# Two schedule changes in a fused attention and MLP kernel: upper halves of the first batch's attention-value products issued early, and the last batch's second MLP half finished tile by tile in separate PSUM banks

A Trainium2 kernel in raw Bass, reviewed for correctness before it was run.

## The reference

~~~python
import numpy as np
import jax
import jax.numpy as jnp
def _softmax(x, axis=-1):
    return jax.nn.softmax(x, axis=axis)
def _gelu(x):
    return jax.nn.gelu(x, approximate=True)
def _silu(x):
    return jax.nn.silu(x)
def _sigmoid(x):
    return jax.nn.sigmoid(x)
def _layernorm(x, axis=-1, eps=1e-05):
    m = jnp.mean(x, axis=axis, keepdims=True)
    v = jnp.var(x, axis=axis, keepdims=True)
    return (x - m) / jnp.sqrt(v + eps)
def _scatter_add(tgt, idx, src, axis=0):
    return tgt.at[idx].add(src)
def _segment_sum(src, seg, n):
    return jax.ops.segment_sum(src, seg, n)
kernel_name = 'mk_adaln_d1_jaxref_r4_e0b12a'
def setup_inputs(seed: int=0):
    np.random.seed(seed)
    _w = jnp.asarray
    def _L0_attn_setup():
        import jax, jax.numpy as jnp
        import numpy as np
        key = jax.random.key(seed)
        k1, k2, k3 = jax.random.split(key, 3)
        N, S, D = (8, 512, 256)
        x = jax.random.normal(k1, (N, S, D), dtype=jnp.float32)
        std = np.sqrt(2.0 / D).astype(np.float32)
        w_lhs = jax.random.normal(k2, (1, 1, D), dtype=jnp.float32) * std
        w_rhs = jax.random.normal(k3, (1, 1, D), dtype=jnp.float32) * std
        return {'x': x, 'w_lhs': w_lhs, 'w_rhs': w_rhs}
    _L0_attn_in = _L0_attn_setup()
    def _L0_ffn_setup():
        import jax, jax.numpy as jnp
        import numpy as np
        HIDDEN = 256
        INTER = 1024
        key = jax.random.key(seed)
        k1, k2, k3, k4, k5 = jax.random.split(key, 5)
        hidden_states = jax.random.normal(k1, (4, 512, HIDDEN), dtype=jnp.float32)
        W1 = jax.random.normal(k2, (HIDDEN, INTER), dtype=jnp.float32) * (1.0 / np.sqrt(HIDDEN))
        b1 = jax.random.normal(k3, (INTER,), dtype=jnp.float32) * 0.02
        W2 = jax.random.normal(k4, (INTER, HIDDEN), dtype=jnp.float32) * (1.0 / np.sqrt(INTER))
        b2 = jax.random.normal(k5, (HIDDEN,), dtype=jnp.float32) * 0.02
        return {'hidden_states': hidden_states, 'W1': W1, 'b1': b1, 'W2': W2, 'b2': b2}
    _L0_ffn_in = _L0_ffn_setup()
    _L0_c = _w((lambda *s: np.random.randn(*s).astype(np.float32) * 0.05)(8, 256))
    _L0_wmod = _w((lambda *s: np.random.randn(*s).astype(np.float32) * 0.05)(256, 6 * 256) * 256 ** (-0.5))
    _d = {'L0_attn_x': _L0_attn_in['x'], 'L0_attn_w_lhs': _L0_attn_in['w_lhs'], 'L0_attn_w_rhs': _L0_attn_in['w_rhs'], 'L0_ffn_W1': _L0_ffn_in['W1'], 'L0_ffn_b1': _L0_ffn_in['b1'], 'L0_ffn_W2': _L0_ffn_in['W2'], 'L0_ffn_b2': _L0_ffn_in['b2'], 'L0_c': _L0_c, 'L0_wmod': _L0_wmod}
    _x0 = _d['L0_attn_x']
    _d['L0_attn_x'] = jax.random.normal(jax.random.fold_in(jax.random.key(seed), 1), (8, 1024, 256), dtype=_x0.dtype)
    del _x0
    return _d
def reference(L0_attn_x, L0_attn_w_lhs, L0_attn_w_rhs, L0_ffn_W1, L0_ffn_b1, L0_ffn_W2, L0_ffn_b2, L0_c, L0_wmod):
    def _L0_attn_ref(x, w_lhs, w_rhs):
        import jax, jax.numpy as jnp
        import numpy as np
        lhs = x * w_lhs
        rhs = x * w_rhs
        scores = jnp.einsum('nsd,ntd->nst', lhs, rhs)
        attn = jax.nn.softmax(scores, axis=2)
        return jnp.einsum('nst,ntd->nsd', attn, x)
    def _L0_ffn_ref(hidden_states, W1, b1, W2, b2):
        import jax, jax.numpy as jnp
        import numpy as np
        HIDDEN = 256
        INTER = 1024
        h = jax.nn.relu(jnp.einsum('bsh,hi->bsi', hidden_states, W1) + b1)
        return jnp.einsum('bsi,ih->bsh', h, W2) + b2
    x = L0_attn_x
    mod = (_silu(L0_c) @ L0_wmod).reshape(L0_c.shape[0], 6, 1, -1)
    sa, ca, ga, sb, cb, gb = (mod[:, 0], mod[:, 1], mod[:, 2], mod[:, 3], mod[:, 4], mod[:, 5])
    ga = (2 * (ga >= 0) - 1) * jnp.maximum(jnp.abs(ga), 0.25)
    gb = (2 * (gb >= 0) - 1) * jnp.maximum(jnp.abs(gb), 0.25)
    h = _layernorm(x, axis=-1) * (1 + ca) + sa
    x = x + ga * _L0_attn_ref(h, L0_attn_w_lhs, L0_attn_w_rhs)
    h = _layernorm(x, axis=-1) * (1 + cb) + sb
    x = x + gb * _L0_ffn_ref(h, L0_ffn_W1, L0_ffn_b1, L0_ffn_W2, L0_ffn_b2)
    return x
_drawn_inputs = setup_inputs
def setup_inputs(seed=0):
    import zlib
    import numpy as np
    out = dict(_drawn_inputs(seed))
    spreads = {}
    factors = {'L0_attn_w_lhs': 8.0, 'L0_attn_w_rhs': 8.0, 'L0_ffn_b1': 8.0, 'L0_ffn_b2': 8.0}
    for name, (base, spread) in spreads.items():
        noise = np.random.default_rng([zlib.crc32(name.encode()), seed]).standard_normal(out[name].shape)
        drawn = base * np.exp(spread * noise) if base else spread * noise
        out[name] = jnp.asarray(drawn.astype(out[name].dtype))
    for name, factor in factors.items():
        out[name] = (out[name] * factor).astype(out[name].dtype)
    return out
~~~

## The kernel before

This version passed the check below.

Parts that the change does not touch are left out, as marked.

~~~python
from contextlib import ExitStack
import concourse.bass as bass
from concourse import mybir
F32 = mybir.dt.float32
F32R = mybir.dt.float32r
ALU = mybir.AluOpType
ACT = mybir.ActivationFunctionType
AX = mybir.AxisListType
P = 128
EPS = 1e-5
BEFORE_STEPS = {
    "pe": """
        MA.0+ T0.0+ MF.1+ MF.0+ T0.1+ SA.0+
    """,
    "act": """
        MA.0+ T0.0+ T0.1+
    """,
    "dve": """
        L1.0+ SI.0+ N0.0+ L1.1+ T0.0+ N0.1+ T0.1+
    """,
    "pool": """
        L1.0+ N0.0+ L1.1+ N0.1+
    """,
    "sp": """
    """,
}
FIRST_STEPS = {
    "pe": """
        SC.0 MF.2 MF.3 SC.1 MD.0 SC.2 SC.3 SC.4 MB.0 SC.5 SC.6 SC.7 AV.0 MB.1 AV.1 AV.2 AV.3 AV.4 AV.5 AV.6
        TP.0 WR.0 AV.7
    """,
    "act": """
        WS.0 EU.0 EX.0 EU.1 EU.2 EX.1 EU.3 L1.0+ EX.2 TH.0+ EX.3 EX.4 EX.5 EX.6 TH.1+ MC.0 EX.7 T2.0
    """,
    "dve": """
        SC.0 MF.0 L1.0+ SC.1 GA.0 SC.2 BH.0+ SC.3 SC.4 SU.0 SU.1 SC.5 SU.2 SC.6 SC.7 SU.3 SB.0 SB.1 SB.2
        SB.3 L1.1+ AV.0 SB.4 SB.5 AV.1 BH.1+ AV.2 SB.6 AV.3 TH.0+ AV.4 SB.7 AV.5 XG.0 TH.1+ AV.6 AV.7 T2.0
        XG.1 VO.0
    """,
    "pool": """
        L1.0+ N1.0+ WS.0 XC.0 XC.1 L1.1+ XC.2 N1.1+ XC.3 L2.0 N2.0 L2.1
    """,
    "sp": """
        AM.0 GB.0 SH.0+ RH.0+ XT.1+ SH.1+ RH.1+ X0.0+
    """,
}
SECOND_STEPS = {
    "pe": """
# ... lines 49 to 71 left out
STEPS = {
# ... lines 73 to 96 left out
LAST_STEPS = {
# ... lines 98 to 110 left out
    """,
    "pool": """
        N2.1- F.0- F.1- XC.0 F.2- F.3- XC.1 F.4- F.5- F.6- XC.2 F.7- F.8- XC.3 F.9- F.10- F.11- L2.0 N2.0
        F.12- F.13- F.14- F.15- L2.1
    """,
    "sp": """
        AM.0 SW.0 SR.0 GA.0- S2.1- X1.0 SW.1 R2.1- SR.1 S2.0 GB.0 O0.0- R2.0 O1.0- O1.1-
    """,
}
AFTER_STEPS = {
    "pe": """
        F.0- F.1- F.2- F.3- F.4- F.5- G.0- G.1- G.2- G.3- G.4- F.6- G.5- F.7- F.8- G.6- F.9- G.7- F.10-
        F.11- G.8- F.12- F.13- G.9- G.10- F.14- G.11- G.12- F.15- G.13- G.14- G.15-
    """,
    "act": """
        F.0- F.1- F.2- F.3- F.4- F.5- T2.1- F.6- F.7- F.8- F.9- F.10- F.11- F.12- F.13- F.14- F.15-
    """,
    "dve": """
        B2.1- XG.2- XG.3- T2.1- OUT.0- OUT.1-
    """,
    "pool": """
        N2.1- F.0- F.1- F.2- F.3- F.4- F.5- F.6- F.7- F.8- F.9- F.10- F.11- F.12- F.13- F.14- F.15-
    """,
    "sp": """
        GA.0- S2.1- R2.1- O0.0- O1.0- O1.1-
    """,
}
class Phase:
    def __init__(self, orders, which, turn_base):
        suffixes = {"-": "prev", "+": "next"}
        self.steps = {}
        for engine, order in orders.items():
            self.steps[engine] = []
            for step in order.split():
                if suffixes.get(step[-1], "this") in which:
                    kind, number = step.rstrip("+-").split(".")
                    self.steps[engine].append((kind, int(number)))
# ... lines 148 to 152 left out
def phases(NB):
    made = {}
    def add(name, which, turn_base, steps):
        made[name] = Phase(steps, which, turn_base)
        return len(made[name].turns)
# ... lines 158 to 165 left out
def block_kernel(nc, x, w_lhs, w_rhs, W1, b1, W2, b2, cT, wmod, out):
    NB, ROWS, D = x.shape
    FF = W1.shape[1]
    T = ROWS // P
    DK = D // P
    FT = FF // P
    HR = ROWS // 2
    HT = T // 2
    QP = 32
    Q = P // QP
    RING = 3
    VW = D + 2
    VP = D + 4
    assert T == 8 and DK == 2 and FT == 8 and HR == 512 and NB >= 4
    NF = 2 * FT
    first_col = [P * j for j in range(T)]
    first_col[3], first_col[7] = 2 * P, 6 * P
    PH = phases(NB)
    x_rows = x.rearrange("b (h t p) d -> b h p t d", p=P, h=2)
    out_rows = out.rearrange("b (h t p) d -> b h p t d", p=P, h=2)
    mod_rows = nc.dram_tensor("mod_rows", [NB, 4, D], F32, kind="Internal").ap()
    score_blocks = nc.dram_tensor("score_blocks", [2, P, Q * 2 * P], F32, kind="Internal").ap()
    block_rows = nc.dram_tensor("block_rows", [P, D * HT], F32, kind="Internal").ap()
    with ExitStack() as ctx:
        sb = lambda name, shape, dt=F32: ctx.enter_context(nc.sbuf_tensor(name, shape, dt))
        psum = lambda name, shape: ctx.enter_context(nc.psum_tensor(name, shape, F32))
        sem = lambda name: ctx.enter_context(nc.semaphore(name))
# ... lines 193 to 200 left out
        S = sb("S", [P, T, ROWS])
        with nc.sbuf_tensor("W1_sb", [P, DK, FF], F32) as W1_sb, nc.sbuf_tensor("W2_sb", [P, FT, D], F32) as W2_sb:
            pass
        with nc.sbuf_tensor("stage", [P, 2, Q, HT, 2, QP], F32) as stage, nc.sbuf_tensor("between", [P, 2, T, P], F32), \
                nc.sbuf_tensor("lower", [P, 2, Q, HT, 2, QP], F32) as lower:
            pass
        Phi, Plo = sb("Phi", [P, RING, T, P], F32R), sb("Plo", [P, RING, T, P], F32R)
        with nc.sbuf_tensor("L_first", [P, DK, ROWS], F32) as L_first, nc.sbuf_tensor("R_first", [P, DK, ROWS], F32) as R_first:
# ... lines 209 to 211 left out
        with nc.sbuf_tensor("V_unsplit", [P, T, 2 * VP], F32) as V_unsplit:
            V_first = V_unsplit[:, :, VP:VP + VW]
        V = sb("V", [P, T, 2 * VP], F32R)
# ... lines 215 to 241 left out
        row_cols = hid[:, 0, 256:256 + NB * 4 * DK]
        by_batch = hid[0:NB * 4 * DK, 0, 384:384 + P]
        score = [psum("score0", [P, ROWS]), psum("score1", [P, ROWS])]
        col = [psum("col0", [P, HR]), psum("col1", [P, HR])]
        acc = psum("acc", [P, 2, 2, D])
        mod_a_ps = score[1][:, 0:2 * DK * NB]
        mod_b_ps = acc[:, 0, 0, 0:4 * DK * NB]
        by_batch_ps = acc[0:NB * 4 * DK, 1, 0, 0:P]
        max_ps = score[1]
        featT_ps = [[col[0][:], col[1][:]], [score[1][:, 0:HR], score[1][:, HR:ROWS]]]
        first_max = [col[0], col[1]]
        first_turn = [score[1][:, 0:HR], score[1][:, HR:ROWS]]
        av_ps = [score[0][:, 0:VW], score[0][:, HR:HR + VW]]
        c_in, scale_in, bias_in = sem("c_in"), sem("scale_in"), sem("bias_in")
        wmod_a_in, wmod_b_in, w_in = sem("wmod_a_in"), sem("wmod_b_in"), sem("w_in")
        mods_stored = sem("mods_stored")
        ln1_in = sem("ln1_in")
        x_in = [sem("x_in0"), sem("x_in1")]
        attn_mod_in, gb_b2_in, gb_in = sem("attn_mod_in"), sem("gb_b2_in"), sem("gb_in")
        stored = [sem("stored0"), sem("stored1")]
        passed = sem("passed")
        const_ready, pool_const = sem("const_ready"), sem("pool_const")
        silu_step, sig_step = sem("silu_step"), sem("sig_step")
        modT_mm, mod_mm, mod_step = sem("modT_mm"), sem("mod_mm"), sem("mod_step")
        row_cols_ready = sem("row_cols_ready")
# ... lines 267 to 276 left out
        mod_l_ready, mod_r_ready = sem("mod_l_ready"), sem("mod_r_ready")
        av_done, av_read, inv_ready = sem("av_done"), sem("av_read"), sem("inv_ready")
        av_scaled, x2_stats, x2_mv = sem("av_scaled"), sem("x2_stats"), sem("x2_mv")
        xc_done, xg_done = sem("xc_done"), sem("xg_done")
        ln1_stats, ln1_mv, ln1_eps, ln1_rstd, ln1_done = sem("ln1_stats"), sem("ln1_mv"), sem("ln1_eps"), sem("ln1_rstd"), sem("ln1_done")
        ln2_eps, ln2_rstd, ln2_done = sem("ln2_eps"), sem("ln2_rstd"), sem("ln2_done")
        v_mean, v_ln, v_hi, v_done = sem("v_mean"), sem("v_ln"), sem("v_hi"), sem("v_done")
        col_done, col_read = sem("col_done"), sem("col_read")
        mod_a_ready, mod_b_ready = sem("mod_a_ready"), sem("mod_b_ready")
        feat_hi, feat_done = sem("feat_hi"), sem("feat_done")
        hid_hi_done, hid_lo_done = sem("hid_hi_done"), sem("hid_lo_done")
        acc_first_done, acc_done, acc_mul, out_done = sem("acc_first_done"), sem("acc_done"), sem("acc_mul"), sem("out_done")
        def wait(eng, semaphore, value):
            if not (isinstance(value, int) and value <= 0):
                eng.wait_ge(semaphore, value)
        def wait_apart(eng, semaphore, value):
            eng.wait_ge(semaphore, value)
            eng.sem_inc(passed, 1)
        def over_batches(eng, part):
            part(-1, PH["before"])
            part(0, PH["first"])
            part(1, PH["second"])
            with eng.Fori(2, NB - 1) as b:
                part(b, PH["middle"])
            part(NB - 1, PH["last"])
# ... lines 302 to 304 left out
        def _(sp):
# ... lines 306 to 325 left out
            def load_turned(turn, without_dma):
                sp.wait_ge(blocks_stored, 16 * (turn - without_dma) + 16)
                for q in range(Q):
                    cols = slice(q * DK * P, (q + 1) * DK * P)
                    sp.dma_start(blocks[q * QP:(q + 1) * QP, :].rearrange("a (i f) -> a i f", i=Q),
                                 block_rows[:, cols].rearrange("(i a) f -> a i f", a=QP)).then_inc(turned, 16)
            def part(b, ph):
                f = b - 1
                for kind, n in ph.steps["sp"]:
                    if kind == "AM":
                        if ph is PH["second"]:
                            sp.wait_ge(av_read, T)
                        else:
                            wait(sp, xc_done, T // 2 * b)
                        sp.dma_start(attn_mod[:].rearrange("p a d -> p (a d)"),
                                     mod_rows[b, 0:2, :].rearrange("a d -> (a d)").partition_broadcast(P)).then_inc(attn_mod_in, 16)
                    elif kind == "GA":
                        sp.dma_start(gb_all[:], mod_rows[f, 2, :].partition_broadcast(P)).then_inc(gb_in, 16)
                    elif kind == "GB":
                        sp.dma_start(gb_b2[:], mod_rows[b, 3, :].partition_broadcast(P)).then_inc(gb_b2_in, 16)
# ... lines 346 to 361 left out
                    elif kind == "XT":
                        sp.wait_ge(blocks_done, ph.turn(b, "TH", 0) + 1 if n == 1 else ph.turn(b, "T2", 1) + 1)
                        sp.dma_start(ln_t[:], x_rows[b + 1, n]).then_inc(ln1_in, 16)
                    elif kind == "X1":
                        sp.wait_ge(xg_done, T // 2 * b)
                        sp.dma_start(x_cur[:, HT:T, :], x_rows[b, 1]).then_inc(x_in[1], 16)
                    elif kind == "X0":
                        sp.wait_ge(xg_done, T // 2 * b + 2)
                        if ph is PH["first"]:
                            sp.wait_ge(ln2_done, 1)
                        sp.dma_start(x_cur[:, 0:HT, :], x_rows[b + 1, 0]).then_inc(x_in[0], 16)
                    elif kind == "O0":
                        sp.wait_ge(out_done, 4 * f + 2)
                        sp.dma_start(out_rows[f, 0], x_mlp[:, 0:HT, :]).then_inc(stored[0], 16)
                    elif kind == "O1":
                        sp.wait_ge(out_done, 4 * f + 3 + n)
                        sp.dma_start(out_rows[f, 1][:, 2 * n:2 * n + 2, :],
                                     x_mlp[:, HT + 2 * n:HT + 2 * n + 2, :]).then_inc(stored[1], 16)
            part(0, PH["first"])
            part(1, PH["second"])
            with sp.Fori(2, NB - 1) as b:
                part(b, PH["middle"])
            part(NB - 1, PH["last"])
            part(NB, PH["after"])
            sp.wait_ge(stored[0], 16 * NB)
            sp.wait_ge(stored[1], 32 * NB + 16)
        @block.tensor
        def _(pe):
            def wmod_part(kk, m, start, width):
                staged, at = (wmod_a, m * D) if m < 2 else (wmod_b, (m - 2) * D)
                return staged[:, kk, at + start:at + start + width]
            def keep_busy(count):
                for _ in range(count):
                    nc.tensor.matmul(score[0][:, 0:P], ident[:], ident[:], start=True, stop=True)
            def modulation_by_feature(part, modT, spare):
                for k in range(DK):
                    for kk in range(DK):
                        last = nc.tensor.matmul(modT[:, k * NB:(k + 1) * NB], wmod_part(kk, part, k * P, P), siluT[:, kk, :],
                                                start=(kk == 0), stop=(kk == DK - 1))
                    keep_busy(spare)
                return last
            def part(b, ph):
                f = b - 1
                def second_layer(i):
                    slot, it = i % RING, i % FT
                    pe.wait_ge(hid_hi_done, NF * f + i + 1)
                    if i == 0:
                        pe.wait_ge(xg_done, T // 2 * f + T // 2)
                    elif it == 0:
                        pe.wait_ge(out_done, 4 * f + 2)
                    for tiles in [range(HT)] if it < FT - 1 else [range(0, 2), range(2, HT)]:
                        for t in tiles:
                            o, hi = acc[:, t // 2, t % 2, :], hid_hi[:, slot, t * P:(t + 1) * P]
                            nc.tensor.matmul(o, hi, W2hi[:, it, :], start=(it == 0 and t % 2 == 0), stop=False, skip_group_check=True)
                            nc.tensor.matmul(o, hi, W2lo[:, it, :], start=False, stop=False, skip_group_check=True)
                        if tiles[0] == 0:
                            pe.wait_ge(hid_lo_done, NF * f + i + 1)
                        for t in tiles:
                            o, lo = acc[:, t // 2, t % 2, :], hid_lo[:, slot, t * P:(t + 1) * P]
                            last = nc.tensor.matmul(o, lo, W2hi[:, it, :], start=False, stop=(it == FT - 1), skip_group_check=True)
                        if tiles[-1] == 1:
                            last.then_inc(acc_first_done, 1)
                    last.then_inc(acc_done, 1)
                for kind, n in ph.steps["pe"]:
                    if kind == "SC":
                        if ph is PH["first"] and n == 0:
                            pe.wait_ge(l_ready, 2 * DK)
                            pe.wait_ge(r_ready, 2 * DK)
                        elif n == 0:
                            pe.wait_ge(feat_done, DK * (ph.turn_base(b) - 1))
                            pe.wait_ge(av_read, T * b - 1)
                        elif ph is PH["first"] and n == 1:
                            pe.wait_ge(modT_ready, 2)
# ... lines 435 to 438 left out
                        else:
                            pe.wait_ge(scores_read, T * b + n - 1)
                        at = first_col[n]
                        left = 0 if n < HT or ph is PH["first"] else HR
                        for lo_col in range(left, ROWS, HR):
# ... lines 444 to 449 left out
                            if n == 0 and lo_col == HR:
                                wait(pe, av_read, T * b)
                            o = score[n % 2][:, start_col:lo_col + HR]
                            tile, cols = slice(n * P, (n + 1) * P), slice(start_col, lo_col + HR)
# ... lines 454 to 460 left out
                        for i in range(left // P, at // P):
                            if i == at // P - 1:
                                pe.wait_ge(scores_read, T * b + i + 1)
                            last = nc.tensor.transpose(score[n % 2][:, i * P:(i + 1) * P], S[:, i, n * P:(n + 1) * P], ident[:])
                        last.then_inc(scores_done, 1)
                    elif kind == "F":
                        half, it = n // FT, n % FT
                        if it == 0:
                            pe.wait_ge(feat_done, DK * (ph.turn_base(b) + half))
                        pe.wait_ge(col_read, NF * f + n + 1)
                        tile, cols = slice(it * P, (it + 1) * P), slice(half * HR, (half + 1) * HR)
                        for kk in range(DK):
                            nc.tensor.matmul(col[n % 2][:], W1hi[:, kk, tile], h2hi[:, kk, cols], start=(kk == 0), stop=False)
                            nc.tensor.matmul(col[n % 2][:], W1hi[:, kk, tile], h2lo[:, kk, cols], start=False, stop=False)
                            last = nc.tensor.matmul(col[n % 2][:], W1lo[:, kk, tile], h2hi[:, kk, cols], start=False, stop=(kk == DK - 1))
                        last.then_inc(col_done, 1)
                    elif kind == "G":
                        second_layer(n)
                    elif kind == "MA":
                        pe.wait_ge(pool_const, 2)
                        keep_busy(20)
                        pe.wait_ge(silu_step, 1)
                        pe.wait_ge(wmod_a_in, 16)
                        for at, m in enumerate((1, 0)):
                            last = modulation_by_feature(m, mod_a_ps[:, at * DK * NB:(at + 1) * DK * NB], 1)
                        last.then_inc(modT_mm, 1)
                        keep_busy(2)
                    elif kind == "T0":
                        pe.wait_ge(v_first[n], HT)
                        if n == 1:
                            pe.wait_ge(modT_ready, 2)
# ... lines 492 to 505 left out
                    elif kind == "MD":
                        pe.wait_ge(row_cols_ready, 1)
                        nc.tensor.transpose(by_batch_ps, row_cols, ident[:]).then_inc(mod_mm, 1)
                    elif kind == "WR":
                        pe.wait_ge(w_ready, 2)
                    elif kind == "MB":
                        pe.wait_ge(scores_read, T * b + HT * (n + 1))
                        if ph is not PH["first"] and n == 1:
                            pe.wait_ge(max_ready, b)
                        for j in range(n * HT, (n + 1) * HT):
                            o = max_ps[:, j * P:(j + 1) * P]
                            if ph is PH["first"]:
                                o = first_max[n][:, j % HT * P:(j % HT + 1) * P]
                            last = nc.tensor.transpose(o, row_max[:, j:j + 1].broadcast_to([P, P]), ident[:])
                        last.then_inc(max_done, 1)
                    elif kind == "TP":
                        pe.wait_ge(ln2_done, 1)
                        for kk in range(DK):
                            for t in range(HT):
                                last = nc.tensor.transpose(first_turn[kk][:, t * P:(t + 1) * P], ln_t[:, t, kk * P:(kk + 1) * P], ident[:])
                            last.then_inc(featT_done if kk == 0 else blocks_done, 1)
                    elif kind == "AV":
                        if n >= 2:
                            pe.wait_ge(av_read, T * b + n - 1)
                        slot, o = n % RING, av_ps[n % 2]
                        if ph is PH["first"]:
                            if n == 0:
                                pe.wait_ge(scores_read, T - 1)
                            if n < HT:
                                pe.wait_ge(exp_upper, n + 1)
                            for t in range(T):
                                if t == (HT if n < HT else 0):
                                    pe.wait_ge(exp_done, n + 1)
                                last = nc.tensor.matmul(o, S[:, t, n * P:(n + 1) * P], V_first[:, t, :], start=(t == 0), stop=(t == T - 1))
                            last.then_inc(av_done, 1)
                            continue
                        pe.wait_ge(phi_done, T * (b - 1) + n + 1)
                        if n == 0:
                            pe.wait_ge(v_done, 2 * b)
                        for t in range(T):
                            nc.tensor.matmul(o, Phi[:, slot, t, :], V[:, t, 0:VW], start=(t == 0), stop=False)
                            nc.tensor.matmul(o[:, 0:D], Phi[:, slot, t, :], V[:, t, VP:VP + D], start=False, stop=False)
                        pe.wait_ge(plo_done, T * (b - 1) + n + 1)
# ... lines 549 to 553 left out
        def _(act):
# ... lines 555 to 557 left out
            def part(b, ph):
                f = b - 1
                for kind, n in ph.steps["act"]:
                    if kind == "F":
                        act.wait_ge(col_done, NF * f + n + 1)
                        if n >= 2:
                            act.wait_ge(hid_lo_done, NF * f + n - 1)
                        nc.scalar.activation(hid[:, n % 2, :], col[n % 2][:], ACT.Relu, bias=b1T[:, n % FT:n % FT + 1]).then_inc(col_read, 1)
                        act.wait_ge(col_read, NF * f + n + 3)
                        if n >= RING:
                            act.wait_ge(acc_done, NF * f + n - RING + 1)
                        nc.scalar.activation(hid_hi[:, n % RING, :], hid[:, n % 2, :], ACT.Copy).then_inc(hid_hi_done, 1)
                    elif kind in ("TH", "T2"):
                        mod = mod_a if kind == "TH" else mod_b
# ... lines 572 to 577 left out
                        if not by_tensor:
                            act.wait_ge(turned, 16 * Q * (turn if ph is PH["first"] else turn - 1) + 16 * Q)
                        for kk in range(DK):
                            wait(act, feat_done, DK * turn + kk - 1)
# ... lines 582 to 588 left out
                            if kind == "TH":
                                if n == 0 and kk == 0:
                                    act.wait_ge(scores_done, T * b + T)
                                nc.scalar.activation(Lhi[:, kk, cols], featT[:, kk, :], ACT.Copy, scale=wl[:, kk:kk + 1])
                                nc.scalar.activation(Rhi[:, kk, cols], featT[:, kk, :], ACT.Copy, scale=wr[:, kk:kk + 1]).then_inc(feat_hi, 1)
                            else:
                                nc.scalar.activation(h2hi[:, kk, cols], featT[:, kk, :], ACT.Copy).then_inc(feat_hi, 1)
                    elif kind == "WS":
                        act.wait_ge(bias_in, 32)
                        act.wait_ge(w_in, 32)
                        nc.scalar.activation(W1hi[:], W1_sb[:], ACT.Copy).then_inc(w_hi_ready, 1)
                        nc.scalar.activation(W2hi[:], W2_sb[:], ACT.Copy).then_inc(w_hi_ready, 1)
                    elif kind == "L1" and n == 0:
                        nc.scalar.activation(mod_a[:], mod_cols[:, b + 1, 0:2 * DK], ACT.Copy).then_inc(mod_a_ready, 1)
# ... lines 603 to 652 left out
        def _(dve):
            V_ = nc.vector
# ... lines 655 to 687 left out
            def part(b, ph):
                f = b - 1
                for kind, n in ph.steps["dve"]:
# ... lines 691 to 739 left out
                    elif kind == "AV":
# ... lines 741 to 744 left out
                        if ph is PH["first"]:
                            if n == 0:
                                dve.wait_ge(attn_mod_in, 16)
                            V_.scalar_tensor_tensor(product, product, inv_sum[:], attn_mod[:, 0, :], ALU.mult, ALU.mult).then_inc(av_scaled, 1)
                            dve.wait_ge(av_scaled, e)
                        dve.wait_ge(xc_done, T // 2 * b + n // 2 + 1)
                        if ph is PH["first"]:
                            V_.tensor_tensor(x_cur[:, n, :], product, x_cur[:, n, :], ALU.add).then_inc(av_read, 1)
                        else:
                            V_.scalar_tensor_tensor(x_cur[:, n, :], product, inv_sum[:], x_cur[:, n, :], ALU.mult, ALU.add).then_inc(av_read, 1)
                        dve.wait_ge(av_read, e)
                        V_.bn_stats(stats[:, n % HT, :], x_cur[:, n, :]).then_inc(x2_stats, 1)
                        wait_apart(dve, x2_stats, e)
# ... lines 758 to 781 left out
                    elif kind == "N0":
                        dve.wait_ge(ln1_rstd, n + 1)
                        for i in range(n * HT, n * HT + 2):
                            V_.tensor_scalar(V_first[:, i, 0:D], x_cur[:, i, :], nm1[:, i:i + 1], rs1[:, i:i + 1], ALU.add, ALU.mult).then_inc(v_first[n], 1)
                    elif kind == "T0":
                        cols = slice(n * HR, (n + 1) * HR)
                        if n == 0:
                            dve.wait_ge(modT_ready, 2)
                            dve.wait_ge(scale_in, 32)
                            V_.tensor_tensor(mod_r[:].rearrange("p (n k) -> p n k", k=DK), mod_cols[:, 0, 0:2 * DK].rearrange("p (n k) -> p n k", k=DK),
                                             wr[:].unsqueeze(1).broadcast_to([P, 2, DK]), ALU.mult).then_inc(mod_r_ready, 1)
                            dve.wait_ge(mod_r_ready, 1)
                        for kk in (1, 0):
# ... lines 795 to 797 left out
                            V_.tensor_scalar(R_first[:, kk, cols], featT_ps[n][kk], mod_r[:, kk:kk + 1], mod_r[:, DK + kk:DK + kk + 1],
                                             ALU.mult, ALU.add).then_inc(r_ready, 1)
                    elif kind == "V":
                        tiles = slice(n * HT, (n + 1) * HT)
                        dve.wait_ge(v_hi, 2 * b + n - 1)
                        V_.tensor_tensor(V[:, tiles, 0:D], ln_v[:], V[:, tiles, VP:VP + D].bitcast(F32), ALU.subtract).then_inc(v_done, 1)
                    elif kind in ("BH", "B2"):
                        if kind == "BH":
# ... lines 806 to 814 left out
                    elif kind in ("TH", "T2"):
                        turn, cols = ph.turn(b, kind, n), slice(n * HR, (n + 1) * HR)
                        for kk in range(DK):
                            dve.wait_ge(feat_hi, DK * turn + kk + 1)
                            if kind == "TH":
                                V_.scalar_tensor_tensor(Llo[:, kk, cols], featT[:, kk, :], wl[:, kk:kk + 1],
                                                        Lhi[:, kk, cols].bitcast(F32), ALU.mult, ALU.subtract)
                                V_.scalar_tensor_tensor(Rlo[:, kk, cols], featT[:, kk, :], wr[:, kk:kk + 1],
                                                        Rhi[:, kk, cols].bitcast(F32), ALU.mult, ALU.subtract).then_inc(feat_done, 1)
                            else:
                                V_.tensor_tensor(h2lo[:, kk, cols], featT[:, kk, :], h2hi[:, kk, cols].bitcast(F32),
                                                 ALU.subtract).then_inc(feat_done, 1)
                    elif kind == "OUT":
                        if n == 0:
                            dve.wait_ge(gb_in, 16 * b)
                            dve.wait_ge(xg_done, T // 2 * b)
                        for a in range(2):
                            if a == 0:
                                dve.wait_ge(acc_first_done, 2 * f + n + 1)
                            else:
                                dve.wait_ge(acc_done, NF * f + FT * (n + 1))
                            V_.tensor_tensor(acc[:, a, :, :], acc[:, a, :, :], gb_all[:].unsqueeze(1).broadcast_to([P, 2, D]),
                                             ALU.mult).then_inc(acc_mul, 1)
                            tiles = slice(n * HT + 2 * a, n * HT + 2 * a + 2)
                            dve.wait_ge(acc_mul, 4 * f + 2 * n + a + 1)
                            V_.tensor_tensor(x_mlp[:, tiles, :], acc[:, a, :, :], x_mlp[:, tiles, :], ALU.add).then_inc(out_done, 1)
                    elif kind == "VL":
                        if n == 0:
                            dve.wait_ge(attn_mod_in, 16 * (b + 1))
                        for t in range(HT):
                            i = n * HT + t
                            dve.wait_ge(v_mean, HT * (2 * b + n - 2) + t + 1)
                            V_.scalar_tensor_tensor(ln_v[:, t, :], ln_v[:, t, :], rs1[:, i:i + 1], attn_mod[:, 0, :], ALU.mult, ALU.mult).then_inc(v_ln, 1)
                    elif kind == "VO":
                        for half in range(2):
                            V_.memset(V[:, :, half * VP + D:half * VP + D + 1].bitcast(F32), 1.0)
                            V_.memset(V[:, :, half * VP + D + 1:half * VP + VW].bitcast(F32), 0.0)
                    elif kind == "XG":
                        batch = b if n < 2 else f
                        if n in (0, 2):
                            wait(dve, stored[n // 2], 16 * batch if n == 0 else 32 * batch + 16)
                            dve.wait_ge(gb_b2_in, 16 * (batch + 1))
                        V_.tensor_tensor(x_mlp[:, 2 * n:2 * n + 2, :], x_cur[:, 2 * n:2 * n + 2, :],
                                        gb_b2[:].unsqueeze(1).broadcast_to([P, 2, D]), ALU.add).then_inc(xg_done, 1)
            over_batches(dve, part)
        @block.gpsimd
        def _(pool):
            G = nc.gpsimd
            G.memset(ident[:], 0.0).then_inc(pool_const, 1)
            pool.wait_ge(pool_const, 1)
            G.affine_select(out=ident[:], in_=ident[:], compare_op=ALU.not_equal, fill=1.0, base=0,
                            pattern=[[-1, P]], channel_multiplier=1).then_inc(pool_const, 1)
            pool.wait_ge(const_ready, 1)
            def statistics(mv, nm, rs, h, eps_done, rstd_done, count):
                tiles = slice(h * HT, (h + 1) * HT)
                G.tensor_scalar(nm[:, tiles], mv[:, tiles, 0], -1.0, 0.0, ALU.mult, ALU.add)
                G.tensor_scalar(var_eps[:], mv[:, tiles, 1], 1.0, EPS, ALU.mult, ALU.add).then_inc(eps_done, 1)
                pool.wait_ge(eps_done, count)
                G.tensor_tensor(rs[:, tiles], var_eps[:], half_power[:], ALU.pow).then_inc(rstd_done, 1)
            def normalise(out_tiles, in_tiles, nm, rs, h, rstd_done, count, done):
                wait_apart(pool, rstd_done, count)
                for t in range(HT):
                    i = h * HT + t
                    last = G.tensor_scalar(out_tiles[:, t, :], in_tiles[:, t, :], nm[:, i:i + 1], rs[:, i:i + 1], ALU.add, ALU.mult)
                last.then_inc(done, 1)
            def part(b, ph):
                f = b - 1
                for kind, n in ph.steps["pool"]:
                    if kind == "F":
                        pool.wait_ge(hid_hi_done, NF * f + n + 1)
                        G.tensor_tensor(hid_lo[:, n % RING, :], hid[:, n % 2, :], hid_hi[:, n % RING, :].bitcast(F32),
                                        ALU.subtract).then_inc(hid_lo_done, 1)
                    elif kind == "L1":
                        if "prev" in ph.has:
                            wait_apart(pool, v_ln, HT * (2 * b + n - 1))
                        wait_apart(pool, ln1_mv, HT * (2 * b + 3 + n))
                        statistics(mv1, nm1, rs1, n, ln1_eps, ln1_rstd, 2 * b + 3 + n)
                    elif kind == "L2":
                        wait_apart(pool, x2_mv, T * b + HT * (n + 1))
                        statistics(mv2, nm2, rs2, n, ln2_eps, ln2_rstd, 2 * b + n + 1)
                    elif kind == "N0":
                        pool.wait_ge(ln1_rstd, n + 1)
                        for i in range(n * HT + 2, (n + 1) * HT):
                            G.tensor_scalar(V_first[:, i, 0:D], x_cur[:, i, :], nm1[:, i:i + 1], rs1[:, i:i + 1], ALU.add, ALU.mult).then_inc(v_first[n], 1)
                    elif kind == "WS":
                        for i, (lo, hi, both) in enumerate(((W1lo, W1hi, W1_sb[:]), (W2lo, W2hi, W2_sb[:]))):
                            pool.wait_ge(w_hi_ready, i + 1)
                            chunk = lo.shape[1] // 2
                            for c in range(0, lo.shape[1], chunk):
# ... lines 904 to 909 left out
                    elif kind == "N2":
                        batch = b if n == 0 else f
                        if n == 1:
                            pool.wait_ge(blocks_done, ph.turn_base(b))
                        elif "next" in ph.has:
                            pool.wait_ge(blocks_done, ph.turn(b, "TH", 1) + 1)
                        else:
                            pool.wait_ge(blocks_done, ph.turn(b, "T2", 1) + 1)
                        normalise(ln_t, x_cur[:, n * HT:(n + 1) * HT, :], nm2, rs2, n, ln2_rstd, 2 * batch + n + 1, ln2_done)
                    elif kind == "XC":
                        if n == 0:
                            pool.wait_ge(attn_mod_in, 16 * (b + 1))
                        pair = x_cur[:, 2 * n:2 * n + 2, :]
                        if ph is PH["first"]:
                            pool.wait_ge(v_first[n // 2], HT)
                        else:
                            pool.wait_ge(v_ln, HT * (2 * b + n // 2 - 1))
                        G.tensor_tensor(pair, pair, attn_mod[:, 1:2, :].broadcast_to([P, 2, D]), ALU.add).then_inc(xc_done, 1)
            over_batches(pool, part)
def kernel(L0_attn_x, L0_attn_w_lhs, L0_attn_w_rhs, L0_ffn_W1, L0_ffn_b1, L0_ffn_W2, L0_ffn_b2, L0_c, L0_wmod):
# ... lines 930 to 946 left out
    args = [nc.dram_tensor(name, a.shape, mybir.dt.from_np(a.dtype), kind="ExternalInput").ap() for name, a in arrays.items()]
    out = nc.dram_tensor("out", arrays["x"].shape, F32, kind="ExternalOutput").ap()
# ... lines 949 to 952 left out
~~~

## The change

The change shortens the start and the tail of the kernel. In the first batch, TensorE now accumulates the upper four key tiles of output tiles 0 and 1 (`AU.0`, `AU.1`) as soon as their exponentials exist, and `AV.0` and `AV.1` add only the lower four. In the last batch, the second half of the MLP accumulates into four score banks that are free by then, so it need not wait for `acc` to be read. A new step, `GT`, finishes the last two hidden tiles one output tile at a time, so that VectorE, GpSimd and the stores can follow tile by tile.

~~~diff
--- before.py
+++ after.py
@@ -25,16 +25,16 @@
     """,
 }
 FIRST_STEPS = {
     "pe": """
-        SC.0 MF.2 MF.3 SC.1 MD.0 SC.2 SC.3 SC.4 MB.0 SC.5 SC.6 SC.7 AV.0 MB.1 AV.1 AV.2 AV.3 AV.4 AV.5 AV.6
-        TP.0 WR.0 AV.7
+        SC.0 MF.2 MF.3 SC.1 MD.0 SC.2 SC.3 SC.4 MB.0 SC.5 SC.6 SC.7 AU.0 AU.1 MB.1 AV.0 AV.1 AV.2 AV.3 AV.4 AV.5
+        AV.6 TP.0 WR.0 AV.7
     """,
     "act": """
-        WS.0 EU.0 EX.0 EU.1 EU.2 EX.1 EU.3 L1.0+ EX.2 TH.0+ EX.3 EX.4 EX.5 EX.6 TH.1+ MC.0 EX.7 T2.0
+        WS.0 EU.0 EU.1 EU.2 EX.0 EX.1 EU.3 EX.2 L1.0+ TH.0+ EX.3 EX.4 EX.5 EX.6 TH.1+ MC.0 EX.7 T2.0
     """,
     "dve": """
-        SC.0 MF.0 L1.0+ SC.1 GA.0 SC.2 BH.0+ SC.3 SC.4 SU.0 SU.1 SC.5 SU.2 SC.6 SC.7 SU.3 SB.0 SB.1 SB.2
+        SC.0 MF.0 L1.0+ SC.1 GA.0 SC.2 BH.0+ SC.3 SC.4 SU.0 SU.1 SC.5 SU.2 SC.6 SC.7 SB.0 SB.1 SU.3 SB.2
         SB.3 L1.1+ AV.0 SB.4 SB.5 AV.1 BH.1+ AV.2 SB.6 AV.3 TH.0+ AV.4 SB.7 AV.5 XG.0 TH.1+ AV.6 AV.7 T2.0
         XG.1 VO.0
     """,
     "pool": """
@@ -119,21 +119,21 @@
 }
 AFTER_STEPS = {
     "pe": """
         F.0- F.1- F.2- F.3- F.4- F.5- G.0- G.1- G.2- G.3- G.4- F.6- G.5- F.7- F.8- G.6- F.9- G.7- F.10-
-        F.11- G.8- F.12- F.13- G.9- G.10- F.14- G.11- G.12- F.15- G.13- G.14- G.15-
+        F.11- G.8- F.12- F.13- G.9- G.10- F.14- G.11- F.15- G.12- G.13- GT.0-
     """,
     "act": """
         F.0- F.1- F.2- F.3- F.4- F.5- T2.1- F.6- F.7- F.8- F.9- F.10- F.11- F.12- F.13- F.14- F.15-
     """,
     "dve": """
-        B2.1- XG.2- XG.3- T2.1- OUT.0- OUT.1-
+        B2.1- XG.2- XG.3- T2.1- OUT.0- F.15- OT.0-
     """,
     "pool": """
-        N2.1- F.0- F.1- F.2- F.3- F.4- F.5- F.6- F.7- F.8- F.9- F.10- F.11- F.12- F.13- F.14- F.15-
+        N2.1- F.0- F.1- F.2- F.3- F.4- F.5- F.6- F.7- F.8- F.9- F.10- F.11- F.12- F.13- F.14- OT.0-
     """,
     "sp": """
-        GA.0- S2.1- R2.1- O0.0- O1.0- O1.1-
+        GA.0- S2.1- R2.1- O0.0- O1.0- OT.2- OT.3-
     """,
 }
 class Phase:
     def __init__(self, orders, which, turn_base):
@@ -250,8 +250,9 @@
         max_ps = score[1]
         featT_ps = [[col[0][:], col[1][:]], [score[1][:, 0:HR], score[1][:, HR:ROWS]]]
         first_max = [col[0], col[1]]
         first_turn = [score[1][:, 0:HR], score[1][:, HR:ROWS]]
+        last_acc = [score[t // 2][:, t % 2 * HR:t % 2 * HR + D] for t in range(HT)]
         av_ps = [score[0][:, 0:VW], score[0][:, HR:HR + VW]]
         c_in, scale_in, bias_in = sem("c_in"), sem("scale_in"), sem("bias_in")
         wmod_a_in, wmod_b_in, w_in = sem("wmod_a_in"), sem("wmod_b_in"), sem("w_in")
         mods_stored = sem("mods_stored")
@@ -285,8 +286,9 @@
         mod_a_ready, mod_b_ready = sem("mod_a_ready"), sem("mod_b_ready")
         feat_hi, feat_done = sem("feat_hi"), sem("feat_done")
         hid_hi_done, hid_lo_done = sem("hid_hi_done"), sem("hid_lo_done")
         acc_first_done, acc_done, acc_mul, out_done = sem("acc_first_done"), sem("acc_done"), sem("acc_mul"), sem("out_done")
+        last_lo_done, tile_done, tile_mul, tile_out, last_out = sem("last_lo_done"), sem("tile_done"), sem("tile_mul"), sem("tile_out"), sem("last_out")
         def wait(eng, semaphore, value):
             if not (isinstance(value, int) and value <= 0):
                 eng.wait_ge(semaphore, value)
         def wait_apart(eng, semaphore, value):
@@ -372,10 +374,16 @@
                         sp.dma_start(x_cur[:, 0:HT, :], x_rows[b + 1, 0]).then_inc(x_in[0], 16)
                     elif kind == "O0":
                         sp.wait_ge(out_done, 4 * f + 2)
                         sp.dma_start(out_rows[f, 0], x_mlp[:, 0:HT, :]).then_inc(stored[0], 16)
+                    elif kind == "OT":
+                        sp.wait_ge(tile_out if n < HT - 1 else last_out, n + 1 if n < HT - 1 else 1)
+                        sp.dma_start(out_rows[f, 1][:, n, :], x_mlp[:, HT + n, :]).then_inc(stored[1], 16)
                     elif kind == "O1":
-                        sp.wait_ge(out_done, 4 * f + 3 + n)
+                        if ph is PH["after"]:
+                            sp.wait_ge(tile_out, 2)
+                        else:
+                            sp.wait_ge(out_done, 4 * f + 3 + n)
                         sp.dma_start(out_rows[f, 1][:, 2 * n:2 * n + 2, :],
                                      x_mlp[:, HT + 2 * n:HT + 2 * n + 2, :]).then_inc(stored[1], 16)
             part(0, PH["first"])
             part(1, PH["second"])
@@ -383,9 +391,9 @@
                 part(b, PH["middle"])
             part(NB - 1, PH["last"])
             part(NB, PH["after"])
             sp.wait_ge(stored[0], 16 * NB)
-            sp.wait_ge(stored[1], 32 * NB + 16)
+            sp.wait_ge(stored[1], 32 * NB + 32)
         @block.tensor
         def _(pe):
             def wmod_part(kk, m, start, width):
                 staged, at = (wmod_a, m * D) if m < 2 else (wmod_b, (m - 2) * D)
@@ -404,21 +412,24 @@
                 f = b - 1
                 def second_layer(i):
                     slot, it = i % RING, i % FT
                     pe.wait_ge(hid_hi_done, NF * f + i + 1)
+                    apart = ph is PH["after"] and i >= FT
                     if i == 0:
                         pe.wait_ge(xg_done, T // 2 * f + T // 2)
+                    elif it == 0 and apart:
+                        pe.wait_ge(av_read, T * NB)
                     elif it == 0:
                         pe.wait_ge(out_done, 4 * f + 2)
                     for tiles in [range(HT)] if it < FT - 1 else [range(0, 2), range(2, HT)]:
                         for t in tiles:
-                            o, hi = acc[:, t // 2, t % 2, :], hid_hi[:, slot, t * P:(t + 1) * P]
-                            nc.tensor.matmul(o, hi, W2hi[:, it, :], start=(it == 0 and t % 2 == 0), stop=False, skip_group_check=True)
+                            o, hi = last_acc[t] if apart else acc[:, t // 2, t % 2, :], hid_hi[:, slot, t * P:(t + 1) * P]
+                            nc.tensor.matmul(o, hi, W2hi[:, it, :], start=(it == 0 and (apart or t % 2 == 0)), stop=False, skip_group_check=True)
                             nc.tensor.matmul(o, hi, W2lo[:, it, :], start=False, stop=False, skip_group_check=True)
                         if tiles[0] == 0:
                             pe.wait_ge(hid_lo_done, NF * f + i + 1)
                         for t in tiles:
-                            o, lo = acc[:, t // 2, t % 2, :], hid_lo[:, slot, t * P:(t + 1) * P]
+                            o, lo = last_acc[t] if apart else acc[:, t // 2, t % 2, :], hid_lo[:, slot, t * P:(t + 1) * P]
                             last = nc.tensor.matmul(o, lo, W2hi[:, it, :], start=False, stop=(it == FT - 1), skip_group_check=True)
                         if tiles[-1] == 1:
                             last.then_inc(acc_first_done, 1)
                     last.then_inc(acc_done, 1)
@@ -475,8 +486,21 @@
                             last = nc.tensor.matmul(col[n % 2][:], W1lo[:, kk, tile], h2hi[:, kk, cols], start=False, stop=(kk == DK - 1))
                         last.then_inc(col_done, 1)
                     elif kind == "G":
                         second_layer(n)
+                    elif kind == "GT":
+                        pe.wait_ge(hid_lo_done, NF * f + NF - 1)
+                        pe.wait_ge(hid_hi_done, NF * f + NF)
+                        for t in range(HT):
+                            o, cols = last_acc[t], slice(t * P, (t + 1) * P)
+                            for i in (NF - 2, NF - 1):
+                                slot, it = i % RING, i % FT
+                                nc.tensor.matmul(o, hid_hi[:, slot, cols], W2hi[:, it, :], start=False, stop=False, skip_group_check=True)
+                                nc.tensor.matmul(o, hid_hi[:, slot, cols], W2lo[:, it, :], start=False, stop=False, skip_group_check=True)
+                                if i == NF - 1 and t == 0:
+                                    pe.wait_ge(last_lo_done, 1)
+                                last = nc.tensor.matmul(o, hid_lo[:, slot, cols], W2hi[:, it, :], start=False, stop=(it == FT - 1), skip_group_check=True)
+                            last.then_inc(tile_done, 1)
                     elif kind == "MA":
                         pe.wait_ge(pool_const, 2)
                         keep_busy(20)
                         pe.wait_ge(silu_step, 1)
@@ -523,18 +547,23 @@
                         for kk in range(DK):
                             for t in range(HT):
                                 last = nc.tensor.transpose(first_turn[kk][:, t * P:(t + 1) * P], ln_t[:, t, kk * P:(kk + 1) * P], ident[:])
                             last.then_inc(featT_done if kk == 0 else blocks_done, 1)
+                    elif kind == "AU":
+                        if n == 0:
+                            pe.wait_ge(scores_read, T - 1)
+                        pe.wait_ge(exp_upper, n + 1)
+                        for t in range(HT):
+                            nc.tensor.matmul(av_ps[n], S[:, t, n * P:(n + 1) * P], V_first[:, t, :], start=(t == 0), stop=False)
                     elif kind == "AV":
                         if n >= 2:
                             pe.wait_ge(av_read, T * b + n - 1)
                         slot, o = n % RING, av_ps[n % 2]
                         if ph is PH["first"]:
-                            if n == 0:
-                                pe.wait_ge(scores_read, T - 1)
-                            if n < HT:
+                            upper = n < 2
+                            if not upper and n < HT:
                                 pe.wait_ge(exp_upper, n + 1)
-                            for t in range(T):
+                            for t in range(HT if upper else 0, T):
                                 if t == (HT if n < HT else 0):
                                     pe.wait_ge(exp_done, n + 1)
                                 last = nc.tensor.matmul(o, S[:, t, n * P:(n + 1) * P], V_first[:, t, :], start=(t == 0), stop=(t == T - 1))
                             last.then_inc(av_done, 1)
@@ -823,8 +852,18 @@
                                                         Rhi[:, kk, cols].bitcast(F32), ALU.mult, ALU.subtract).then_inc(feat_done, 1)
                             else:
                                 V_.tensor_tensor(h2lo[:, kk, cols], featT[:, kk, :], h2hi[:, kk, cols].bitcast(F32),
                                                  ALU.subtract).then_inc(feat_done, 1)
+                    elif kind == "F":
+                        dve.wait_ge(hid_hi_done, NF * f + n + 1)
+                        V_.tensor_tensor(hid_lo[:, n % RING, :], hid[:, n % 2, :], hid_hi[:, n % RING, :].bitcast(F32),
+                                         ALU.subtract).then_inc(last_lo_done, 1)
+                    elif kind == "OT":
+                        for t in range(HT):
+                            dve.wait_ge(tile_done, t + 1)
+                            V_.tensor_tensor(ln_v[:, t, :], last_acc[t], gb_all[:], ALU.mult).then_inc(tile_mul, 1)
+                        dve.wait_ge(tile_mul, HT)
+                        V_.tensor_tensor(x_mlp[:, T - 1, :], ln_v[:, HT - 1, :], x_mlp[:, T - 1, :], ALU.add).then_inc(last_out, 1)
                     elif kind == "OUT":
                         if n == 0:
                             dve.wait_ge(gb_in, 16 * b)
                             dve.wait_ge(xg_done, T // 2 * b)
@@ -883,8 +922,12 @@
                     if kind == "F":
                         pool.wait_ge(hid_hi_done, NF * f + n + 1)
                         G.tensor_tensor(hid_lo[:, n % RING, :], hid[:, n % 2, :], hid_hi[:, n % RING, :].bitcast(F32),
                                         ALU.subtract).then_inc(hid_lo_done, 1)
+                    elif kind == "OT":
+                        for t in range(HT - 1):
+                            pool.wait_ge(tile_mul, t + 1)
+                            G.tensor_tensor(x_mlp[:, HT + t, :], ln_v[:, t, :], x_mlp[:, HT + t, :], ALU.add).then_inc(tile_out, 1)
                     elif kind == "L1":
                         if "prev" in ph.has:
                             wait_apart(pool, v_ln, HT * (2 * b + n - 1))
                         wait_apart(pool, ln1_mv, HT * (2 * b + 3 + n))
~~~

## The check

The check is the build for the chip, then a run in the instruction-level simulator with its race detector on. The run must end, and the outputs must be finite and agree with the reference within bounds. The ways it can end:

A. it passes
B. a data race: two accesses to the same memory (SBUF, PSUM or DRAM) that nothing orders, a PSUM bank conflict among them
C. a semaphore race: a wait that different increments can meet, or an increment or clear that is not ordered with a wait and can change what the wait sees
D. deadlock or hang: instructions wait on each other for ever, whether the build finds the cycle, the simulator stops, or the run times out
E. NaN or inf turns up in an output or on the way
F. wrong values: finite, but they differ from the reference by more than the check allows
G. a read of memory that was never written or still holds another tile's data, or an access out of bounds
H. the build refuses the kernel: no space, an operand or instruction that the hardware rules do not allow, or a check of the builder such as low-precision accumulation
I. the chip stops the program with an error

## The review, before the run

**Score banks reused by `last_acc` (highest risk).**
- The four slices are `score[0]` and `score[1]` at columns 0 and 512, 256 wide. That is one 2 KiB bank each.
- `G.8` writes them after `pe.wait_ge(av_read, T * NB)`, which is 64. VectorE gives eight `av_read` increments per batch, so 64 is reached exactly at the last attention read.
- Earlier readers of `score[1]` (score copies, `max_ps`) come before the last exponential. That feeds AV on TensorE, which feeds `av_read`, so they are ordered too.
- `TP` and `T0` use these banks only in the opening phases.
- `start=(it == 0 and (apart or t % 2 == 0))` starts each bank once. The skill's PSUM page says a start clears flags over the whole bank, so one tile per bank is right.
- While VectorE reads tile t, TensorE writes tile t+1 in another bank.

**Hidden ring in the tail (f = 7, NF·f = 112).**
- ScalarE `F.15` needs `acc_done` ≥ 125, which is `G.12`. `G.12` runs before `GT`, so the missing increments of `G.14` and `G.15` are not awaited.
- TensorE `F.15` needs the Relu of `F.13`. ScalarE reaches it after `F.12`'s high part, which needs `G.9`. `G.9` comes earlier in the order, so there is no cycle.
- `F.15` needs `hid_lo_done` ≥ 126 and `GT` needs ≥ 127. GpSimd ends at 127 with `F.14`.
- VectorE's `F.15` writes `hid_lo` slot 0, last read by `G.12`. The order is `G.12`, `acc_done`, ScalarE, `hid_hi_done` ≥ 128, VectorE.
- `GT` reads slots 2 and 0 with `it` 6 and 7, adds all three split products, and waits for `last_lo_done` before the last low part.

**Tail outputs.**
- `tile_done` and `tile_mul` reach 4, `tile_out` reaches 3 and `last_out` reaches 1. Each semaphore has one incrementing engine.
- `ln_v` is scratch here. Its last visible readers end before batch 7's AV through `v_hi` and `v_done`.
- `x_mlp` from `XG.2` and `XG.3` is ordered before GpSimd's add: `OUT.0` waits for `xg_done` ≥ 32 on VectorE, and `tile_mul` follows. The same step waits for `gb_in`, which covers `gb_all`.
- `O1.0` waits for `tile_out` ≥ 2 and stores tiles 4 and 5. `OT.2` waits for 3 and `OT.3` for `last_out`, so every row is stored once.
- The last batch now adds 48 to `stored[1]` instead of 32, so the old total of 32·NB+16 becomes 32·NB+32, as awaited.
- `out_done` ≥ 4f+2 still comes from `OUT.0`. Nobody awaits the two increments that `OUT.1` gave.

**First batch.**
- `AU.0` keeps `scores_read` ≥ 7, so `SC.6` has left `score[0]`. `exp_upper` ≥ 1 and ≥ 2 cover the S columns that are read.
- Nothing between `AU` and `AV` writes those two banks: `MB.1` writes `col[1]`.
- `AV.0` and `AV.1` start at t = 4 with `start` false, wait for `exp_done`, and stop at t = 7.
- Two groups stay open, but in different banks, so a group check per bank has nothing to refuse.
- `MB.1` no longer follows an `exp_done` wait. Its own `scores_read` ≥ 8 covers `row_max`, as the matching wait does for `MB.0`. `col[1]` was released by `l_ready` and `r_ready` before `SC.0`.
- `EU.0` and `EU.1` depend on `SU.0` and `SU.1`, which need only `MB.0`. `MB.1` is not in their chain, so there is no deadlock.

**Reordered SU/SB and EU/EX (least trust).** These bodies are not shown. VectorE issues `SB.0 SB.1 SU.3 SB.2`, and ScalarE consumes `EX.0 EX.1 EU.3 EX.2` in the same order. With separate counters this is safe. With one shared counter, `EX.1` would need six increments, which include `SU.3`, so `EU.3` is still covered. Moving `L1.0+` behind `EX.2` puts it directly before `TH.0+`. That relies on a wait on `mod_a_ready` that is not shown, and the old order needed it too.

**Operands and numerics.** The new VectorE product has one PSUM input, and GpSimd touches only SBUF. Only the first batch's AV is split, and its order of summation is unchanged.

Chances: A 87%, B 5%, C 1%, D 2%, E 0.5%, F 1.5%, G 1%, H 2%, I 0%.
Forecast: A.

## The result

The version passed the check. It also gave the right result on a Trainium2 chip.

## Which parts matter

Each of these was run through the same check:

- the change without its part at lines 376 to 387 (from `elif kind == "O1":`) of the kernel before: deadlocked ("DeadlockException: Deadlock detected! / simulate(): machine quiescent with 5 timeline(s) still parked — deadlock: /   core 0 I-355: parked on SemWait { wait: SyncWait { sync_type: semaphore, id: 184, ant_name: Some("out_done"), wait_mode: sem_ge_imm, wait_value: Some(31), wait_reg: None }, receive_overhead_ns: 0 }")

## Why

**The sync engine's waits, the one place a run decides.** `OUT.1-` is gone from VectorE's closing list, and in the printed code only `OUT` steps raise `out_done`. Batches 0 to 6 give 4 each, so 28, and `OUT.0-` of batch 7 gives 2 more, so 30. In code order the sync engine does `O0.0-`, which waits for 4·7+2 = 30, and then `O1.0-`. The old line `sp.wait_ge(out_done, 4 * f + 3 + n)` asks there for 31.

The run without this part parks on `out_done` with `wait_value: Some(31)`. This is not a cycle, since the value has no producer left. The new line `sp.wait_ge(tile_out, 2)` replaces it, and GpSimd raises `tile_out` three times.

The same part holds the sync engine's `OT` branch and the final total. The old total, 32·NB+16 = 272, implies 16 increments from lines left out. The new sum is 16 + 7·32 + 16 (`O1.0`) + 32 (`OT.2`, `OT.3`) = 288 = 32·NB+32. With 272 kept, the final wait could be met with one store still in flight (not run).

**PSUM reuse.** Each `last_acc` slice lies in its own bank: `score[t // 2]` at column 0 or 512. `pe.wait_ge(av_read, T * NB)` holds `G.8` until 64 attention reads are done. Starting every bank needs `start=(it == 0 and (apart or t % 2 == 0))`. With the old condition, tiles 1 and 3 would have had no start and could have added to what earlier steps left in those banks, for tile 1 an attention sum (not run). Two tiles in one bank would have let the second start clear the first's flags, by the Trainium skill's PSUM page. It would also have put VectorE's reads beside TensorE's writes in one bank.

**The hidden ring.** With f = 7, ScalarE's `F.15` needs `acc_done` ≥ 112+15−3+1 = 125, which is `G.12`. TensorE runs `G.12` and `G.13` before `GT.0-`, so 125 comes without `G.14` and `G.15`. VectorE's `F.15` waits for `hid_hi_done` ≥ 128, so it overwrites `hid_lo` slot 0 only after `G.12` has read it. GpSimd's `F.14` brings `hid_lo_done` to 127, the value `GT` awaits. Because VectorE signals `last_lo_done`, `hid_lo_done` keeps one incrementing engine.

**Split attention.** `AU` covers t = 0..3 with the start, and `AV.0` and `AV.1` cover t = 4..7 with the stop. The `scores_read` ≥ 7 wait moved with the first write to `AU.0`. The two open sums lie in different banks, and `MB.1`, issued while both are open, writes `col[1]`.

Whether the ScalarE reorder is needed for more than speed is open. `EU.1` now precedes `EX.0`. If `EX.0` depends on `MB.1` through `SB.0`, the old order would close a loop: TensorE holds `AU.1` before `MB.1`, and ScalarE would hold `EX.0` before `EU.1`. In the printed code `MB.1` transposes the row maxima of tiles 4 to 7, so a need of `SB.0` for it is not evident. Those bodies are left out, and this was not run.

**Not settled.** Only one part was left out in a run. The bank choice, the ring counts, the `AU` split and the reorders rest on the whole version passing and on reading. The gain in time is not shown. The tool text names one of five parked timelines, so the other four waits are unknown.

## On a chip

The result states that this version also gave the right result on a Trainium2 chip, so correctness there does not rest on the simulator alone. How often it ran is not shown; the Trainium skill's PSUM page says overlapping accesses by two engines to one bank and quadrant raise an error and can return wrong data, and here the bank-per-tile layout and the `av_read` and `tile_done` waits in the code are what keep TensorE and VectorE apart in the `last_acc` banks.

## The review in hindsight

The forecast was right. The deciding step was the recount of what the removed `OUT.1` had supplied: "Nobody awaits the two increments that `OUT.1` gave", together with "`O1.0` waits for `tile_out` ≥ 2". The run without the sync-engine part confirms this from the other side, since the old wait asks for 31 and only 30 increments remain. The sum of 48 for the last batch's stores was also right.

The ring count, with `acc_done` ≥ 125 met by `G.12` before `GT`, closed the other likely hang.

The review is thinner on the ScalarE reorder. It checked that `EU.0` and `EU.1` do not depend on `MB.1`, but did not say why `EU.1` now stands before `EX.0`, which may be what keeps `AU.1` from a deadlock. The bodies that would settle this are left out.

## What to carry to other kernels

When a step that increments a semaphore is removed or moved to a new semaphore, add up what remains and compare it with every wait, including those on engines that only store results. Here 30 increments against a wait for 31 was enough to stop the machine. When work moves into other PSUM banks, check that the first matmul of the new sum in each bank has a start, that no second start falls in a bank while a sum there is still open, since a start clears the flags over a whole bank, and that the bank's earlier readers are waited for. Recount the final store total when one large store is split into several.
